# A change to a kernel

A Trainium2 kernel in Tile for eight cores. Each change is traced through the code before it is run; then its result is given, and at the end why.

## The inputs

From the reference program:

~~~python
kernel_name = 'mk_flamingo_gated_d2_seqx_r4_cd4c29'
~~~

The reference program's inputs, by name, type and shape, before any split over the cores:

~~~text
x: bfloat16 [1, 2048, 256]
ctx_1024: bfloat16 [1, 1601, 256]
g_xattn: bfloat16 [2]
g_ffn: bfloat16 [2]
L0_xattn_Wq: bfloat16 [256, 256]
L0_xattn_bq: bfloat16 [256]
L0_xattn_Wkv: bfloat16 [256, 512]
L0_xattn_bkv: bfloat16 [512]
L0_xattn_Wo: bfloat16 [256, 256]
L0_xattn_bo: bfloat16 [256]
L0_ffn_weight: bfloat16 [256, 256]
L0_ffn_bias: bfloat16 [256]
L1_xattn_w_q: bfloat16 [256, 1024]
L1_xattn_w_k: bfloat16 [256, 1024]
L1_xattn_w_v: bfloat16 [256, 1024]
L1_xattn_w_o: bfloat16 [1024, 256]
L1_ffn_router_w: bfloat16 [8, 256]
L1_ffn_w1: bfloat16 [8, 256, 512]
L1_ffn_w2: bfloat16 [8, 512, 256]
~~~

## The kernel

This version passes the check below.

~~~python
import math
import ml_dtypes
import numpy as np
import concourse.bass as bass
from concourse import mybir
BF = mybir.dt.bfloat16
F32 = mybir.dt.float32
ACTF = mybir.ActivationFunctionType
ALU = mybir.AluOpType
AX = mybir.AxisListType
GROUPS = [list(range(8))]
NK = 1601
NKT = 13
NKP = 1664
LAST = NK - 12 * 128
EIGHT = ("core_a", "core_b", "hbm")
def input_shard_spec():
    return {
        "L1_xattn_w_k": (None, EIGHT),
        "L1_xattn_w_v": (None, EIGHT),
    }
def _b(a):
    return np.asarray(a, np.float32).astype(ml_dtypes.bfloat16)
def _pieces(v, n):
    out, rest = [], np.asarray(v, np.float64)
    for _ in range(n):
        p = _b(rest).astype(np.float64)
        out.append(p)
        rest = rest - p
    return out
def _tables():
    slopes = np.asarray([2.0 ** (-8.0 * (h + 1) / 16) for h in range(16)], np.float32)
    s1, s2 = _pieces(slopes, 2)
    ident = np.eye(128)
    u = np.zeros((128, 4, 2, 16))
    mask = np.zeros((128, 2))
    for h in range(16):
        g, r = divmod(h, 4)
        b, j = divmod(r, 2)
        row = 64 * b
        mask[row + 16 * j : row + 16 * j + 16, j] = 0.25
        for ll in range(16):
            u[row + ll, g, j, ll] = s1[h]
            u[row + 16 + ll, g, j, ll] = s2[h]
    kaug = np.zeros((32, NKP))
    j = np.arange(NK)
    hi, lo = (j // 128) * 128, j % 128
    kaug[0, :NK] = kaug[1, :NK] = hi
    kaug[2, :NK] = kaug[3, :NK] = lo
    kaug[4:7, :NK] = 1.0
    iota8 = np.tile(np.arange(8.0), (128, 1))
    static = np.concatenate([ident, u.reshape(128, 128), iota8, mask], axis=1)
    qaug = np.zeros((8, 2, 32, 2, 2, 4, 2, 128))
    dper = np.zeros((8, 128, 128))
    l = np.arange(256)
    jl = np.arange(128)
    for c in range(8):
        ic = np.maximum(8 * l + c - 447, 0).astype(np.float64)
        for h in range(16):
            g, r = divmod(h, 4)
            a = _pieces((s1[h] + s2[h]) * ic, 3)
            rows = [np.full(256, -s1[h]), np.full(256, -s2[h])] * 2 + a
            for i, v in enumerate(rows):
                v = v.reshape(2, 128)
                qaug[c, r // 2, i, 0, :, g, r % 2] = v
                qaug[c, r // 2, i, 1, :, g, r % 2] = -v
        for ll in range(16):
            for row in (ll, 16 + ll, 64 + ll, 80 + ll):
                dper[c, row] = 2.0 * np.minimum(jl - 8 * ll - c - 1, 0)
    return _b(static), _b(kaug), _b(qaug), _b(dper)
S_ID, S_U, S_IO, S_MK, S_W = 0, 128, 256, 264, 266
def _units():
    order = [(0, 0), (1, 0), (0, 3), (0, 1), (0, 2), (1, 3), (1, 1), (1, 2)]
    quads = [(0, t, g, kt) for t, g in order for kt in range(NKT)]
    pairs = [(1, t, p, kt) for t in range(2) for p in range(8) for kt in range(NKT)]
    return [quads[u : u + 2] for u in range(0, len(quads), 2)] + [pairs[u : u + 4] for u in range(0, len(pairs), 4)]
STEP = 1
def kernel(tc, ins, outs):
    nc = tc.nc
    pe, dve, act, pool, sp = nc.tensor, nc.vector, nc.scalar, nc.gpsimd, nc.sync
    static, kaug_np, qaug_np, d_np = _tables()
    c_static = nc.inline_tensor(static, name="c_static")
    c_kaug = nc.inline_tensor(kaug_np, name="c_kaug")
    c_qaug = nc.inline_tensor(qaug_np, name="c_qaug")
    c_d = nc.inline_tensor(d_np, name="c_d")
    x_d, ctx_d, out_d = ins["x"], ins["ctx_1024"], outs[0]
    pid = nc.scalar.partition_id()
    from contextlib import ExitStack
    with ExitStack() as es:
        cp = es.enter_context(tc.sbuf_pool(name="const", bufs=1))
        wk = es.enter_context(tc.sbuf_pool(name="work", bufs=2))
        pp = es.enter_context(tc.sbuf_pool(name="probs", bufs=4))
        ups = es.enter_context(tc.psum_pool(name="units", bufs=3))
        mps = es.enter_context(tc.psum_pool(name="misc", bufs=1))
        acp = es.enter_context(tc.psum_pool(name="accs", bufs=1))
        def T(shape, dt, name, pool_=cp, **kw):
            return pool_.tile(shape, dt, name=name, **kw)
        def M(name, dt=F32):
            return mps.tile([128, 512 if dt == F32 else 1024], dt, name=name, tag="m")
        early = [True]
        def U(name, dt=F32):
            return ups.tile([128, 2, 512 if dt == F32 else 1024], dt, name=name, tag="u")
        def BG(dt=F32):
            return U("bg", dt)[:, 0, :] if early[0] else M("bg", dt)
        def warm(dst, n, w=512, start=True):
            for _ in range(n):
                pe.matmul(
                    dst, zz[:, 0:128], zz[:, 0:w], start=start, stop=True, skip_group_check=True
                )
        cst = T([128, S_W], BF, "cst")
        ctx = cp.tile([128, NKT, 256], BF, name="ctx", tag="ctxy")
        xb = T([128, 2, 256], BF, "xb")
        xv = x_d[0].rearrange("(t p c) d -> p t c d", p=128, c=8)
        dtab = T([128, 128], BF, "dtab")
        qd = cp.tile([128, 2, 2, 4, 2, 128], BF, name="qd", tag="w2")
        k0 = cp.tile([128, 4, NKP], BF, name="k0", tag="k0h")
        zz = T([128, 512], BF, "zz")
        dve.memset(zz[:].bitcast(F32), 0.0)
        def wtile(name, ko, n):
            return T([128, ko, n], BF, "w_" + name)
        def wload(t_, name, eng):
            return eng.dma_start(out=t_[:], in_=ins[name][:, :].rearrange("(k p) n -> p k n", p=128))
        latest, mid_exp = [None], [None]
        def after(inst):
            if latest[0] is not None:
                tc.add_manual_dep(
                    inst if isinstance(inst, mybir.Instruction) else inst.ins, latest[0],
                    mybir.DependencyInfo(mybir.DependencyClass.Sync, mybir.DependencyReason.DATA),
                    reason="paced by the attention units",
                )
            return inst
        wkv = wtile("kv", 2, 512)
        wq = wtile("q", 2, 256)
        wqp, wkp = T([128, 2, 4, 96], BF, "wqp"), T([128, 2, 4, 96], BF, "wkp")
        bqp = T([1, 4, 96], BF, "bqp")
        for padded in (wqp, wkp):
            dve.memset(padded[:], 0.0)
        dve.memset(bqp[:], 0.0)
        def spread(dst, src, eng):
            halves = src.rearrange("p k (g b c) -> p k g b c", g=4, b=2)
            for b in range(2):
                eng(dst[:, :, :, 64 * b : 64 * b + 32], halves[:, :, :, b])
        gts = T([128, 4], BF, "gts")
        dve.memset(gts[:], 0.0)
        tg0 = T([128, 4], F32, "tg0")
        def ctx_load(a, b):
            sp.dma_start(out=ctx[:, a:b, :], in_=ctx_d[0, 128 * a : 128 * b, :].rearrange("(k p) d -> p k d", p=128))
        wkv_d = ins["L0_xattn_Wkv"].rearrange("(k p) n -> p k n", p=128)
        qa_d = c_qaug[bass.ds(pid, 1)].rearrange("o b i s t g r l -> b (o i) s t g (r l)")
        def q_aug(t, g0, g1):
            for b in range(2):
                act.dma_start(
                    out=qd[64 * b + 32 : 64 * b + 64, :, t, g0:g1].rearrange("p s g r l -> p s (g r l)"),
                    in_=qa_d[b][:, :, t, g0:g1].rearrange("i s g f -> i s (g f)"),
                )
        def k_aug(eng, g0, g1):
            for b in range(2):
                eng.dma_start(
                    out=k0[64 * b + 32 : 64 * b + 64, g0:g1, :],
                    in_=c_kaug[:, :].unsqueeze(1).to_broadcast([32, g1 - g0, NKP]),
                )
        ctx_load(0, 4)
        act.dma_start(out=xb[:, 0, :], in_=xv[:, 0, bass.ds(pid, 1), :].rearrange("p o d -> p (o d)"))
        sp.dma_start(out=cst[:], in_=c_static[:, :])
        sp.dma_start(out=wkv[:, :, 0:256], in_=wkv_d[:, :, 0:256])
        wload(wq, "L0_xattn_Wq", sp)
        act.activation(tg0[:], gts[:], ACTF.Exp)
        q_aug(0, 0, 1)
        act.dma_start(out=dtab[:], in_=c_d[bass.ds(pid, 1)].rearrange("o p f -> p (o f)"))
        for b in range(2):
            pool.dma_start(
                out=bqp[:, :, 64 * b : 64 * b + 32],
                in_=ins["L0_xattn_bq"].rearrange("(o g b c) -> o b g c", o=1, g=4, b=2)[:, b],
            )
        k_aug(pool, 0, 1)
        ctx_load(4, 8)
        sp.dma_start(out=wkv[:, :, 256:512], in_=wkv_d[:, :, 256:512])
        ctx_load(8, 12)
        sp.dma_start(out=ctx[0:LAST, 12, :], in_=ctx_d[0, 1536:NK, :])
        ident = cst[:, S_ID : S_ID + 128]
        utab = cst[:, S_U : S_U + 128].rearrange("p (g r l) -> p g r l", g=4, r=2)
        mask = cst[:, S_MK : S_MK + 2]
        iota8 = cst[:, S_IO : S_IO + 8]
        bias = T([1, 512], BF, "bias")
        onesr = T([1, 128], BF, "onesr")
        dve.memset(onesr[:], 1.0)
        mhalf = T([128, 1], F32, "mhalf")
        rcs = T([128, 4, 16], F32, "rcs")
        ones = T([128, 1], BF, "ones")
        dve.memset(ones[:], 1.0)
        flag = T([1, 1], mybir.dt.int32, "flag")
        dve.memset(mhalf[:], -0.5)
        B_O, B_F = 0, 256
        bos = T([1, 512], BF, "bos")
        ctxT = T([128, 2, NKP], BF, "ctxT")
        pool.memset(ctxT[:, :, NK:NKP], 0.0)
        v0 = T([128, NKT, 16, 17], BF, "v0")
        pool.memset(v0[:, :, :, 16:17], 1.0)
        wkl, wvl = wtile("k1", 2, 128), wtile("v1", 2, 128)
        wo0, wf = wtile("o0", 2, 256), wtile("f", 2, 256)
        wq1, wo1 = wtile("q1", 2, 1024), wtile("o1", 8, 256)
        bv = T([128, 2], BF, "bv")
        rwb = T([8, 256], BF, "rwb")
        w1 = cp.tile([128, 8, 2, 512], BF, name="w1", tag="w1")
        w2 = None
        tg = T([128, 4], F32, "tg")
        def late_loads():
            k_aug(sp, 1, 4)
            wload(wkl, "L1_xattn_w_k", sp)
            wload(wvl, "L1_xattn_w_v", sp)
            sp.dma_start(out=bos[:, 0:256], in_=ins["L0_xattn_bo"].rearrange("(o d) -> o d", o=1))
            sp.dma_start(out=bos[:, 256:512], in_=ins["L0_ffn_bias"].rearrange("(o d) -> o d", o=1))
            sp.dma_start(out=bv[:], in_=ins["L0_xattn_bkv"][256:512].rearrange("(k p) -> p k", p=128))
            sp.dma_start(out=gts[:, 0:2], in_=ins["g_xattn"][:].partition_broadcast(128))
            sp.dma_start(out=gts[:, 2:4], in_=ins["g_ffn"][:].partition_broadcast(128))
            wload(wo0, "L0_xattn_Wo", sp)
            sp.dma_start(out=rwb[:], in_=ins["L1_ffn_router_w"][:, :])
            wload(wq1, "L1_xattn_w_q", sp)
            wload(wo1, "L1_xattn_w_o", sp)
        def load_w1():
            after(sp.dma_start(out=w1[:], in_=ins["L1_ffn_w1"].rearrange("e (k p) f -> p e k f", p=128)))
        def load_w2():
            nonlocal w2
            w2 = cp.tile([128, 8, 4, 256], BF, name="w2", tag="w2")
            sp.dma_start(out=w2[:], in_=ins["L1_ffn_w2"].rearrange("e (k p) f -> p e k f", p=128))
        def bias0():
            pool.tensor_copy(bias[0:1, B_F : B_F + 256], bos[:, 256:512])
            psb = BG()
            for k in range(2):
                pe.matmul(psb[0:1, 0:256], bv[:, k : k + 1], wo0[:, k, :], start=k == 0, stop=k == 1)
            dve.tensor_tensor(bias[0:1, B_O : B_O + 256], psb[0:1, 0:256], bos[:, 0:256], ALU.add)
            act.activation(tg[:], gts[:], ACTF.Tanh)
        def ctx_chunk(c):
            kts = range(4 * c, min(4 * c + 4, NKT))
            w = sum(128 if k < 12 else LAST for k in kts)
            split = c == 0
            if not split:
                ps = BG(BF)
            for d in range(2):
                o = 0 if split else 512 * d
                if split:
                    ps = BG(BF)
                for i, k in enumerate(kts):
                    n = 128 if k < 12 else LAST
                    pe.transpose(ps[:, o + i * 128 : o + i * 128 + n], ctx[0:n, k, d * 128 : d * 128 + 128], ident[0:n, 0:n])
                if split:
                    (dve.tensor_copy if d == 0 else act.copy)(ctxT[:, d, 0:w], ps[:, 0:w])
            if not split:
                act.copy(ctxT[:, :, c * 512 : c * 512 + w], ps[:].rearrange("p (d w) -> p d w", d=2)[:, :, 0:w])
        def k0_staged(st, g0, ng, c):
            ps = BG()
            w = min(512, NKP - 512 * c)
            cols = slice(512 * c, 512 * c + w)
            for k in range(2):
                pe.matmul(
                    ps[0 : 64 * ng, 0:w], wkv[:, k, 64 * g0 : 64 * g0 + 64 * ng], ctxT[:, k, cols],
                    start=k == 0, stop=k == 1,
                )
            dve.tensor_copy(st[0 : 64 * ng, cols], ps[0 : 64 * ng, 0:w])
            if c % 2:
                cols = slice(512 * (c - 1), 512 * c + w)
                for i in range(2 * ng):
                    b = 64 * (i % 2)
                    sp.dma_start(out=k0[b : b + 32, g0 + i // 2, cols], in_=st[32 * i : 32 * i + 32, cols])
        def evac(dst, src, on_act):
            (act.copy if on_act else dve.tensor_copy)(dst, src)
        def k0_chunk(g, c, on_act=False):
            ps = BG()
            w = min(512, NKP - 512 * c)
            cols = slice(512 * c, 512 * c + w)
            for k in range(2):
                pe.matmul(ps[0:96, 0:w], wkp[:, k, g], ctxT[:, k, cols], start=k == 0, stop=k == 1)
            evac(k0[0:32, g, cols], ps[0:32, 0:w], on_act)
            evac(k0[64:96, g, cols], ps[64:96, 0:w], False)
        def v0_chunk(i, on_act=False):
            kts = range(2 * i, min(2 * i + 2, NKT))
            ps = BG()
            for n, kt in enumerate(kts):
                for k in range(2):
                    pe.matmul(
                        ps[:, 256 * n : 256 * n + 256], ctxT[:, k, 128 * kt : 128 * kt + 128], wkv[:, k, 256:512],
                        start=k == 0, stop=k == 1,
                    )
            n = len(kts)
            evac(
                v0[:, 2 * i : 2 * i + n, :, 0:16],
                ps[:, 0 : 256 * n].rearrange("p (n h d) -> p n h d", n=n, h=16),
                on_act,
            )
        def rstd_of(mv, name):
            ve = wk.tile([128, 1], F32, name=name + "ve")
            dve.tensor_scalar(ve[:], mv[:, 1:2], 1e-5, None, ALU.add)
            rs = wk.tile([128, 1], F32, name=name + "rs")
            pool.tensor_tensor(rs[:], ve[:], mhalf[:], ALU.pow)
            return rs
        def ln_stats(x_ap, name):
            st = wk.tile([128, 6], F32, name=name + "st")
            after(dve.bn_stats(st[:], x_ap))
            mv = wk.tile([128, 2], F32, name=name + "mv")
            dve.bn_aggr(mv[:], st[:])
            return mv, rstd_of(mv, name)
        def ln_apply(x_ap, ms, name, dt=BF):
            xn = wk.tile([128, 256], dt, name=name + "xn")
            dve.tensor_scalar(xn[:], x_ap, ms[0][:, 0:1], ms[1][:], ALU.subtract, ALU.mult)
            return xn
        def transposed(src, n, name, ps=None, out=None, i0=0):
            if out is None:
                out = wk.tile([128, n, 128], BF, name=name)
            if ps is None:
                ps = M(name + "p", BF)
            for i in range(n):
                pe.transpose(ps[:, 128 * i : 128 * i + 128], src[:, 128 * (i0 + i) : 128 * (i0 + i) + 128], ident)
            dve.tensor_copy(out[:, i0 : i0 + n, :], ps[:, 0 : 128 * n].rearrange("p (n w) -> p n w", n=n))
            return out
        def keep(gen, box):
            box.append((yield from gen))
        def run(gen):
            for _ in gen:
                pass
        X = [T([128, 256], F32, f"x_{t}") for t in range(2)]
        def q0_group(ps, xT, t, g, eng=None):
            o = ps[0:96, 0:128]
            for k in range(2):
                pe.matmul(o, wqp[:, k, g], xT[:, k, :], start=k == 0, stop=False)
            pe.matmul(o, bqp[:, g], onesr[:], start=False, stop=True)
            for b in range(2):
                rows = slice(64 * b, 64 * b + 32)
                dve.tensor_tensor(
                    qd[rows, 0, t, g], o[rows].unsqueeze(1).to_broadcast([32, 2, 128]),
                    mask[rows].unsqueeze(2).to_broadcast([32, 2, 128]), ALU.mult,
                )
            for b in range(2):
                rows = slice(64 * b, 64 * b + 32)
                (eng or pool).tensor_copy(qd[rows, 1, t, g], qd[rows, 0, t, g])
        def q0_proj(t):
            ms = ln_stats(xb[:, t, :], "l0")
            yield 1
            xn = ln_apply(xb[:, t, :], ms, "l0")
            yield 1
            xT = transposed(xn, 2, f"xT0{t}")
            yield 1
            for g in (0, 3, 1, 2):
                q0_group(M("q0p"), xT, t, g)
                yield 1
        def score0(t, g, kt, dst):
            l0, l1 = 128 * t, 128 * t + 128
            x0, x1 = 16 * kt + 56, 16 * kt + 72
            cx0, cx1 = max(x0, l0), min(x1, l1)
            re = min(max(x1, l0), l1)
            for b in range(2):
                rows = slice(64 * b, 64 * b + 64)
                ops = []
                lhs = k0[rows, g, 128 * kt : 128 * kt + 128]
                if re > l0:
                    ops.append((lhs, qd[rows, 0, t, g, :, 0 : re - l0], l0, re))
                if re < l1:
                    ops.append((lhs, qd[rows, 1, t, g, :, re - l0 :], re, l1))
                if cx1 > cx0:
                    ops.append((dtab[rows, :], utab[rows, g, :, cx0 - x0 : cx1 - x0], cx0, cx1))
                for i, (a, q, c0, c1) in enumerate(ops):
                    pe.matmul(
                        dst[:, b, :, c0 - l0 : c1 - l0], a, q, start=i == 0, stop=i == len(ops) - 1,
                        skip_group_check=len(ops) > 1,
                    )
        def score1(t, p, kt, dst):
            pe.matmul(dst, k1[:, p, 128 * kt : 128 * kt + 128], q1d[t][:, p], start=True, stop=True)
        def attend(tasks):
            accs = {}
            def pv(h):
                unit, pt, width = h
                flat = pt[:].rearrange("p b w -> p (b w)")
                while unit:
                    layer, t, p, kt = unit.pop(0)
                    s = width - len(unit) - 1
                    nh, dh = (4, 16) if layer == 0 else (2, 64)
                    dd = dh + 1
                    if kt == 0:
                        accs[0] = acp.tile([128, 512], F32, name="acc", tag="acc")[:, 0 : nh * dd]
                    rows = 128 if kt < 12 else LAST
                    for b in range(nh):
                        v = v0[0:rows, kt, nh * p + b, :] if layer == 0 else v1[0:rows, p, kt, b, :]
                        c = 128 * (4 * (b // 2) + 2 * s + b % 2 if layer == 0 else nh * s + b)
                        pe.matmul(
                            accs[0][:, dd * b : dd * b + dd],
                            flat[0:rows, c : c + 128],
                            v,
                            start=kt == 0 and b == 0,
                            stop=kt == NKT - 1,
                            skip_group_check=True,
                        )
                    if kt == NKT - 1:
                        av = accs[0].rearrange("p (b d) -> p b d", b=nh)
                        rc = rcs[:, 2 * layer + t, nh * p : nh * p + nh].unsqueeze(2)
                        dve.reciprocal(rc, av[:, :, dh:dd])
                        dve.tensor_tensor(
                            OO[layer][t][:, nh * p : nh * p + nh, :], av[:, :, 0:dh], rc.to_broadcast([128, nh, dh]), ALU.mult
                        )
                        return False
                return True
            bg, chains = [], []
            def chain_step():
                if chains and next(chains[0], 0) == 0:
                    chains.pop(0)
            def fill(i):
                unit = units[i]
                ps = U("un")
                flat = ps[:].rearrange("p b w -> p (b w)")
                n = 1024 * len(unit) // (4 if unit[0][0] else 2)
                for s, (layer, t, p, kt) in enumerate(unit):
                    if layer == 0:
                        score0(
                            t, p, kt, ps[:, :, 256 * s : 256 * s + 256].rearrange("p b (r l) -> p b r l", r=2)
                        )
                    else:
                        score1(t, p, kt, flat[:, 256 * s : 256 * s + 256].rearrange("p (r l) -> p r l", r=2))
                pt = pp.tile([128, 2, 512], BF, name="pt", tag="pt")
                latest[0] = act.activation(pt[:].rearrange("p b w -> p (b w)")[:, 0:n], flat[:, 0:n], ACTF.Exp).ins.name
                held.append((list(unit), pt, len(unit)))
                if i == 84:
                    mid_exp[0] = latest[0]
            held = []
            units = _units()
            i = 0
            while i < len(units):
                step = STEP if i >= 6 else 1
                early[0] = i < 7
                n0 = len(held)
                for j in range(i, min(i + step, len(units))):
                    fill(j)
                    for f in tasks.get(("mid", j), []):
                        f()
                    bg += tasks.get(("bg", j), [])
                    if ("chain", j) in tasks:
                        chains.append(tasks["chain", j])
                extra = []
                if bg:
                    extra.append(bg.pop(0))
                if chains:
                    extra.append(chain_step)
                if bg and step == 2:
                    extra.append(bg.pop(0))
                if chains and step == 2:
                    extra.append(chain_step)
                if i < 6:
                    n0 = max(0, len(held) - (3 if i < 4 else 2))
                while n0:
                    if pv(held[0]):
                        held.pop(0)
                        n0 -= 1
                    if extra:
                        extra.pop(0)()
                for f in extra:
                    f()
                i += step
            for h in held:
                while not pv(h):
                    pass
            assert not bg and not chains
        def guard_flag():
            ok = wk.tile([128, 64], F32, name="ok")
            r = rcs[:].rearrange("p a h -> p (a h)")
            dve.tensor_scalar(ok[:], r, 1e18, None, ALU.is_le)
            dve.scalar_tensor_tensor(ok[:], r, 1e-24, ok[:], ALU.is_ge, ALU.mult)
            okm = wk.tile([128, 1], BF, name="okm")
            dve.tensor_reduce(okm[:], ok[:], AX.X, ALU.min)
            ps = M("okp")
            pe.matmul(ps[0:1, 0:1], okm[:], ones[:], start=True, stop=True)
            dve.tensor_scalar(flag[:], ps[0:1, 0:1], 127.5, None, ALU.is_lt)
        def safe_attention(layer, t, O):
            dd = 17 if layer == 0 else 65
            dh = dd - 1
            for h in range(16):
                S = cp.tile([128, NKP], F32, name="S", tag="w1")
                p, b = divmod(h, 2)
                for lo, hi in ((0, 1024), (1024, NK)):
                    if layer == 0:
                        g, r = divmod(h, 4)
                        rows = slice(64 * (r // 2), 64 * (r // 2) + 64)
                        qs = [qd[rows, i, t, g, r % 2, :] for i in range(2)]
                        kk = k0[rows, g, :]
                    else:
                        qs, kk = [q1d[t][:, p, b, :]], k1[:, p, :]
                    for n, q in enumerate(qs):
                        ps = U("un")
                        for i in range(2):
                            c0, c1 = lo + 512 * i, min(lo + 512 * i + 512, hi)
                            pe.matmul(ps[:, i, 0 : c1 - c0], q, kk[:, c0:c1], start=True, stop=True)
                        flat = ps[:].rearrange("p b w -> p (b w)")[:, 0 : hi - lo]
                        if n == 0:
                            dve.tensor_copy(S[:, lo:hi], flat)
                        else:
                            dve.tensor_tensor(S[:, lo:hi], flat, S[:, lo:hi], ALU.min)
                nm = wk.tile([128, 1], F32, name="nm")
                dve.tensor_reduce(nm[:], S[:, 0:NK], AX.X, ALU.max, negate=True)
                acc = M("acc")
                for i, (lo, hi) in enumerate(((0, 1024), (1024, NK))):
                    P = pp.tile([128, 2, 512], BF, name="pt", tag="pt")
                    Pf = P[:].rearrange("p b w -> p (b w)")
                    act.activation(Pf[:, 0 : hi - lo], S[:, lo:hi], ACTF.Exp, bias=nm[:, 0:1])
                    ps = U("un", BF)
                    PT = pp.tile([128, 2, 512], BF, name="pt", tag="pt")
                    kts = range(8 * i, min(8 * i + 8, NKT))
                    for kt in kts:
                        n = 128 if kt < 12 else LAST
                        c = 128 * (kt - 8 * i)
                        pe.transpose(ps[0:n, 0, c : c + 128], Pf[:, c : c + n], ident)
                    PTf = PT[:].rearrange("p b w -> p (b w)")
                    full = 1024 if i == 0 else 512
                    dve.tensor_copy(PTf[:, 0:full], ps[:, 0, 0:full])
                    if i == 1:
                        dve.tensor_copy(PTf[0:LAST, 512:640], ps[0:LAST, 0, 512:640])
                    for kt in kts:
                        n = 128 if kt < 12 else LAST
                        c = 128 * (kt - 8 * i)
                        v = v0[0:n, kt, h, :] if layer == 0 else v1[0:n, p, kt, b, :]
                        pe.matmul(acc[:, 0:dd], PTf[0:n, c : c + 128], v, start=kt == 0, stop=kt == NKT - 1)
                rc = wk.tile([128, 1], F32, name="src")
                dve.reciprocal(rc[:], acc[:, dh:dd])
                dve.tensor_scalar(O[:, h, :], acc[:, 0:dh], rc[:, 0:1], None, ALU.mult)
        def safe_path():
            nonlocal k0, w1, w2, qd
            latest[0] = None
            k0 = cp.tile([128, 4, NKP], BF, name="k0", tag="k0h")
            qd = cp.tile([128, 2, 2, 4, 2, 128], BF, name="qd", tag="w2")
            k_aug(sp, 0, 4)
            for t in range(2):
                q_aug(t, 0, 4)
            for g in range(4):
                for c in range(4):
                    k0_chunk(g, c)
            for t in range(2):
                run(q0_proj(t))
                safe_attention(0, t, O0[t])
                run(out_proj0(t, O0[t]))
                run(ffn0(t))
                run(q1_proj(t))
                safe_attention(1, t, O1[t])
                run(out_proj1(t, O1[t]))
            w1 = cp.tile([128, 8, 2, 512], BF, name="w1", tag="w1")
            sp.dma_start(out=w1[:], in_=ins["L1_ffn_w1"].rearrange("e (k p) f -> p e k f", p=128))
            load_w2()
            for t in range(2):
                box = []
                run(keep(route(t), box))
                xT, lg = box[0]
                we = gates(lg)
                for e in range(8):
                    ph = M("upa")
                    up(e, xT, ph)
                    hT = pp.tile([128, 2, 512], BF, name="pt", tag="pt")
                    act.activation(hT[:, e % 2, :], ph[:], ACTF.Gelu)
                    down(t, e, hT, we)
        def out_proj0(t, O):
            oT = transposed(O[:].rearrange("p h d -> p (h d)"), 2, "oT0")
            yield 1
            ps = M("o0p")
            for k in range(2):
                pe.matmul(ps[:, 0:256], oT[:, k, :], wo0[:, k, :], start=k == 0, stop=False)
            pe.matmul(ps[:, 0:256], onesr[:], bias[:, B_O : B_O + 256], start=False, stop=True)
            dve.scalar_tensor_tensor(X[t][:], ps[:, 0:256], tg[:, 0:1], xb[:, t, :], ALU.mult, ALU.add)
        def mx(src, n, name):
            f = 256 * n
            nb = 8 * n
            am = wk.tile([128, nb], F32, name=name + "am")
            s3 = src.rearrange("p (b k) -> p b k", k=32)
            dve.tensor_reduce(am[:], s3, AX.X, ALU.max, apply_absolute_value=True)
            sc = wk.tile([128, nb], F32, name=name + "sc")
            dve.tensor_scalar(sc[:], am[:], 1.0 / 7.5, 1e-30, ALU.mult, ALU.max)
            iv = wk.tile([128, nb], F32, name=name + "iv")
            dve.reciprocal(iv[:], sc[:])
            v = wk.tile([128, f], F32, name=name + "v")
            v3 = v[:].rearrange("p (b k) -> p b k", k=32)
            dve.tensor_tensor(v3, s3, iv[:].unsqueeze(2).to_broadcast([128, nb, 32]), ALU.mult)
            m2 = wk.tile([128, f], F32, name=name + "m2")
            I32 = mybir.dt.int32
            dve.tensor_scalar(m2[:].bitcast(I32), v[:].bitcast(I32), 0x7F800000, None, ALU.bitwise_and)
            dve.tensor_scalar(m2[:], m2[:], 1.0, 1.5 * 2.0**20, ALU.max, ALU.mult)
            dve.scalar_tensor_tensor(v[:], v[:], -(2.0**-20), m2[:], ALU.add, ALU.add)
            yield 1
            dve.tensor_tensor(v[:], v[:], m2[:], ALU.subtract)
            o = wk.tile([128, f], BF, name=name + "o")
            dve.tensor_tensor(
                o[:].rearrange("p (b k) -> p b k", k=32), v3, sc[:].unsqueeze(2).to_broadcast([128, nb, 32]), ALU.mult
            )
            return o
        wdT = T([128, 2, 256], BF, "wdT")
        def ffn_weight():
            wd = []
            for o in range(2):
                wd.append((yield from mx(wf[:, o, :], 1, "mx")))
                yield 1
            ps = M("wdp", BF)
            for o in range(2):
                for i in range(2):
                    pe.transpose(
                        ps[:, 256 * i + 128 * o : 256 * i + 128 * o + 128],
                        wd[o][:, 128 * i : 128 * i + 128],
                        ident,
                    )
            dve.tensor_copy(wdT[:], ps[:, 0:512].rearrange("p (i o) -> p i o", i=2))
        def ffn0(t):
            ms = ln_stats(X[t][:], "l1")
            yield 1
            xn = ln_apply(X[t][:], ms, "l1", F32)
            xd = yield from mx(xn[:], 1, "mx")
            yield 1
            xT = transposed(xd, 2, "xT1")
            yield 1
            ps = M("f0p")
            for k in range(2):
                pe.matmul(ps[:, 0:256], xT[:, k, :], wdT[:, k, :], start=k == 0, stop=False)
            pe.matmul(ps[:, 0:256], onesr[:], bias[:, B_F : B_F + 256], start=False, stop=True)
            dve.scalar_tensor_tensor(X[t][:], ps[:, 0:256], tg[:, 2:3], X[t][:], ALU.mult, ALU.add)
        q1d = [T([128, 8, 2, 128], BF, f"q1d{t}") for t in range(2)]
        def q1_zero(t):
            after(pool.memset(q1d[t][0:64, :, 1, :], 0.0))
            after(pool.memset(q1d[t][64:128, :, 0, :], 0.0))
        def q1_proj(t):
            ms = ln_stats(X[t][:], "l2")
            yield 1
            xn = ln_apply(X[t][:], ms, "l2")
            yield 1
            xT = transposed(xn, 2, "xT2")
            yield 1
            for half in range(2):
                ps = M("q1p")
                for i in range(4):
                    p = 4 * half + i
                    for k in range(2):
                        pe.matmul(
                            ps[:, 128 * i : 128 * i + 128], wq1[:, k, 128 * p : 128 * p + 128], xT[:, k, :],
                            start=k == 0, stop=k == 1,
                        )
                for b in range(2):
                    rows = slice(64 * b, 64 * b + 64)
                    dve.tensor_scalar(
                        q1d[t][rows, 4 * half : 4 * half + 4, b, :],
                        ps[rows, :].rearrange("p (i l) -> p i l", i=4), 0.125, None, ALU.mult,
                    )
                if half == 0:
                    yield 1
        def out_proj1(t, O):
            oT = transposed(O[:].rearrange("p h d -> p (h d)"), 8, "oT1")
            yield 1
            ps = M("o1p")
            for k in range(8):
                pe.matmul(ps[:, 0:256], oT[:, k, :], wo1[:, k, :], start=k == 0, stop=k == 7)
            dve.scalar_tensor_tensor(X[t][:], ps[:, 0:256], tg[:, 1:2], X[t][:], ALU.mult, ALU.add)
        rwT = T([128, 2, 8], BF, "rwT")
        def router_weight():
            ps = M("rwp", BF)
            for k in range(2):
                pe.transpose(ps[:, 16 * k : 16 * k + 8], rwb[:, 128 * k : 128 * k + 128], ident[0:8, 0:8])
            dve.tensor_copy(rwT[:], ps[:, 0:32].rearrange("p (k e) -> p k e", k=2)[:, :, 0:8])
        y = [T([128, 256], BF, f"y_{t}") for t in range(2)]
        hpre = cp.tile([128, 8, 512], BF, name="hpre", tag="k0h")
        def route(t):
            ms = ln_stats(X[t][:], "l3")
            yield 1
            xn = ln_apply(X[t][:], ms, "l3")
            yield 1
            xT = transposed(xn, 2, "xT3")
            yield 1
            return xT, router(xT)
        def router(xT):
            ps = M("lgp")
            for k in range(2):
                pe.matmul(ps[:, 0:8], xT[:, k, :], rwT[:, k, :], start=k == 0, stop=k == 1)
            lg = wk.tile([128, 8], F32, name="lg")
            dve.tensor_copy(lg[:], ps[:, 0:8])
            return lg
        def gates(lg):
            mx8 = wk.tile([128, 8], F32, name="mx8")
            ix8 = wk.tile([128, 8], mybir.dt.uint32, name="ix8")
            dve.max_with_indices(mx8[:], ix8[:], lg[:])
            ixf = wk.tile([128, 2], F32, name="ixf")
            dve.tensor_copy(ixf[:], ix8[:, 0:2])
            df = wk.tile([128, 1], F32, name="df")
            dve.tensor_tensor(df[:], mx8[:, 0:1], mx8[:, 1:2], ALU.subtract)
            th = wk.tile([128, 1], F32, name="th")
            act.activation(th[:], df[:], ACTF.Tanh, scale=0.5)
            ww = wk.tile([128, 2], F32, name="ww")
            dve.tensor_scalar(ww[:, 0:1], th[:], 0.5, 0.5, ALU.mult, ALU.add)
            dve.tensor_scalar(ww[:, 1:2], th[:], -0.5, 0.5, ALU.mult, ALU.add)
            dve.tensor_scalar(ww[:], ww[:], tg[:, 3:4], None, ALU.mult)
            wa = wk.tile([128, 8], F32, name="wa")
            dve.tensor_scalar(wa[:], iota8, ixf[:, 0:1], ww[:, 0:1], ALU.is_equal, ALU.mult)
            we = wk.tile([128, 8], F32, name="we")
            dve.tensor_scalar(we[:], iota8, ixf[:, 1:2], ww[:, 1:2], ALU.is_equal, ALU.mult)
            dve.tensor_tensor(we[:], we[:], wa[:], ALU.add)
            return we
        def up(e, xT, dst):
            for f in range(4):
                for k in range(2):
                    pe.matmul(
                        dst[:, 128 * f : 128 * f + 128], w1[:, e, k, 128 * f : 128 * f + 128], xT[:, k, :],
                        start=k == 0, stop=k == 1,
                    )
        def down(t, e, hT, we):
            pw = M("w2p") if e % 2 else acp.tile([128, 512], F32, name="acc", tag="acc")
            for f in range(4):
                pe.matmul(pw[:, 0:256], hT[:, e % 2, 128 * f : 128 * f + 128], w2[:, e, f, :], start=f == 0, stop=f == 3)
            dst = X[t][:] if e < 7 else y[t][:]
            dve.scalar_tensor_tensor(dst, pw[:, 0:256], we[:, e : e + 1], X[t][:], ALU.mult, ALU.add)
        k1 = T([128, 8, NKP], BF, "k1")
        v1 = T([128, 8, NKT, 2, 65], BF, "v1")
        kst = cp.tile([128, NKP], BF, name="kst", tag="k1m")
        kst3 = cp.tile([128, NKP], BF, name="kst3", tag="v1m")
        k1m = [None]
        v1m = None
        def k1_part(c):
            nonlocal v1m
            if c == 0:
                v1m = cp.tile([128, NKT, 2, 65], BF, name="v1m", tag="v1m")
                pool.memset(v1m[:, :, :, 64:65], 1.0)
                k1m[0] = cp.tile([128, NKP], BF, name="k1m", tag="k1m")
            ps = BG()
            a, b = 512 * c, min(512 * c + 512, NKP)
            for k in range(2):
                pe.matmul(ps[:, 0 : b - a], wkl[:, k, :], ctxT[:, k, a:b], start=k == 0, stop=k == 1)
            dve.tensor_copy(k1m[0][:, a:b], ps[:, 0 : b - a])
        def v1_part(i):
            kts = range(4 * i, min(4 * i + 4, NKT))
            ps = BG()
            for n, kt in enumerate(kts):
                for k in range(2):
                    pe.matmul(
                        ps[:, 128 * n : 128 * n + 128], ctxT[:, k, 128 * kt : 128 * kt + 128], wvl[:, k, :],
                        start=k == 0, stop=k == 1,
                    )
            n = len(kts)
            dve.tensor_copy(
                v1m[:, 4 * i : 4 * i + n, :, 0:64],
                ps[:, 0 : 128 * n].rearrange("p (i b d) -> p i b d", b=2, d=64),
            )
        def exchange():
            with tc.collective(replica_groups=GROUPS, shared_outs=[k1[:], v1[:]], sems=2) as cc:
                i0 = cc.remote_dma_broadcast_einops(k1[:], k1m[0][:], remote_sem=cc.sems[0], repeat="R p f -> S p R f")
                v1f = v1[:].rearrange("p r k b d -> p r (k b d)")
                i1 = cc.remote_dma_broadcast_einops(
                    v1f, v1m[:].rearrange("p k b d -> p (k b d)"), remote_sem=cc.sems[1], repeat="R p f -> S p R f"
                )
                cc.wait_inc(cc.sems[0], i0, acquire=[k1[:]])
                cc.wait_inc(cc.sems[1], i1, acquire=[v1[:]])
        O0 = [T([128, 16, 16], BF, f"O0{t}") for t in range(2)]
        O1 = [T([128, 16, 64], BF, f"O1{t}") for t in range(2)]
        OO = [O0, O1]
        ET = mybir.EngineType
        with tc.manual_schedule(engines={ET.Activation}):
            wm = U("wm")
            spread(wkp, wkv[:, :, 0:256], dve.tensor_copy)
            spread(wqp, wq[:], dve.tensor_copy)
            warm(wm[:, 0, :], 5)
            st0 = wk.tile([128, 6], F32, name="l0st")
            dve.bn_stats(st0[:], xb[:, 0, :])
            mv0 = wk.tile([128, 2], F32, name="l0mv")
            dve.bn_aggr(mv0[:], st0[:])
            ms = (mv0, rstd_of(mv0, "l0"))
            ctx_chunk(0)
            warm(wm[:, 0, :], 2)
            act.dma_start(out=xb[:, 1, :], in_=xv[:, 1, bass.ds(pid, 1), :].rearrange("p o d -> p (o d)"))
            q_aug(0, 1, 4)
            q_aug(1, 0, 4)
            k0_chunk(0, 0, True)
            xT0 = transposed(ln_apply(xb[:, 0, :], ms, "l0"), 2, "xT00")
            ctx_chunk(1)
            q0_group(M("q0p"), xT0, 0, 0, dve)
            late_loads()
            st = {}
            def moe_a():
                st["xT"], st["lg"] = yield from route(0)
                yield 1
                st["we"] = gates(st["lg"])
                for e in range(8):
                    ph = M("upa")
                    up(e, st["xT"], ph)
                    dve.tensor_copy(hpre[:, e, :], ph[:])
                    yield 1
            def chain(*gens):
                for g in gens:
                    yield from g
            nop = lambda: None
            K = lambda c: (lambda: k0_chunk(0, c))
            V = lambda i, a=False: (lambda: v0_chunk(i, a))
            Q = lambda c: (lambda: k0_staged(kst, 1, 2, c))
            K3 = lambda c: (lambda: k0_staged(kst3, 3, 1, c))
            KV = lambda i: [lambda: k1_part(i), lambda: v1_part(i)]
            G = lambda g: (lambda: q0_group(M("q0p"), xT0, 0, g))
            C = lambda c: (lambda: ctx_chunk(c))
            tasks = {
                ("mid", 0): [K(1), V(0, True)],
                ("mid", 1): [C(2), V(1)],
                ("mid", 2): [K(2), V(2, True)],
                ("mid", 3): [C(3), V(3)],
                ("mid", 4): [K(3), V(4, True)],
                ("mid", 5): [V(5)],
                ("mid", 6): [V(6)],
                ("chain", 2): q0_proj(1),
                ("bg", 5): [K3(c) for c in range(4)] + [G(3), Q(0), Q(1), Q(2), Q(3), G(1)]
                + [f for i in range(4) for f in KV(i)][:4] + [G(2)]
                + [f for i in range(4) for f in KV(i)][4:] + [exchange, bias0, router_weight],
                ("mid", 16): [lambda: after(wload(wf, "L0_ffn_weight", sp))],
                ("mid", 28): [lambda: q1_zero(0), lambda: q1_zero(1)],
                ("chain", 26): ffn_weight(),
                ("chain", 35): chain(out_proj0(0, O0[0]), ffn0(0), q1_proj(0)),
                ("bg", 53): [load_w1, load_w2],
                ("chain", 54): chain(out_proj0(1, O0[1]), ffn0(1), q1_proj(1)),
                ("chain", 80): chain(out_proj1(0, O1[0]), moe_a()),
            }
            attend(tasks)
            we_a = st["we"]
            ha = []
            for j in range(4):
                hT = pp.tile([128, 2, 512], BF, name="pt", tag="pt")
                act.activation(hT[:], hpre[:, 2 * j : 2 * j + 2, :], ACTF.Gelu)
                ha.append(hT)
            guard_flag()
            run(out_proj1(1, O1[1]))
            ms = ln_stats(X[1][:], "l3")
            for e in range(4):
                down(0, e, ha[e // 2], we_a)
            xn = ln_apply(X[1][:], ms, "l3")
            xT = transposed(xn, 2, "xT3")
            hb = []
            def up_b(j):
                ph = U("upb")
                for e in (2 * j, 2 * j + 1):
                    up(e, xT, ph[:, e % 2, :])
                hT = pp.tile([128, 2, 512], BF, name="pt", tag="pt")
                act.activation(hT[:], ph[:], ACTF.Gelu)
                hb.append(hT)
            lg = router(xT)
            we = gates(lg)
            up_b(0)
            for e in (4, 5):
                down(0, e, ha[e // 2], we_a)
            up_b(1)
            for e in (6, 7):
                down(0, e, ha[e // 2], we_a)
            for e in range(8):
                if e in (0, 2):
                    up_b(e // 2 + 2)
                down(1, e, hb[e // 2], we)
            bad = nc.values_load(flag[:], min_val=0, max_val=1)
            with tc.If(bad > 0, preferred_fallthrough_block=False):
                safe_path()
            yy = cp.tile([128, 2, 8, 256], BF, name="yall", tag="ctxy")
            yall = [yy[:, t] for t in range(2)]
            with tc.collective(replica_groups=GROUPS, shared_outs=yall, sems=2) as cc:
                latest[0] = mid_exp[0]
                for one in cc.barrier_signals:
                    after(one)
                for t in range(2):
                    inc = cc.remote_dma_broadcast_einops(yall[t], y[t][:], remote_sem=cc.sems[t], repeat="R p f -> S p R f")
                    cc.wait_inc(cc.sems[t], inc, acquire=[yall[t]])
            for t in range(2):
                sp.dma_start(
                    out=out_d[0, 1024 * t : 1024 * t + 1024, :].rearrange("(p r) d -> p r d", r=8), in_=yall[t]
                )
~~~

## The check

Each version is built for the chip and then run in the instruction-level simulator with its race detector on. The run must end, and the outputs must be finite and agree with the reference within bounds. A version can fail by a data race, a semaphore race, a deadlock, NaN or inf, wrong values, a read of memory that it has not written, or a refusal by the build. The simulator fills memory that was never written with NaN and refuses most reads of bytes that still belong to an earlier tile. Tile gives a tile its slot at its first write; tiles of one tag take their slots in the order in which the code first writes them, while other ready work may be reordered; a deadlock over slots is found when the kernel is built.

## Change 1, to the kernel above

~~~diff
--- before.py
+++ after.py
@@ -272,19 +272,21 @@
                 pe.matmul(ps[0:96, 0:w], wkp[:, k, g], ctxT[:, k, cols], start=k == 0, stop=k == 1)
             evac(k0[0:32, g, cols], ps[0:32, 0:w], on_act)
             evac(k0[64:96, g, cols], ps[64:96, 0:w], False)
-        def v0_chunk(i, on_act=False):
-            kts = range(2 * i, min(2 * i + 2, NKT))
+        def v0_chunk(g0, ng, i, on_act=False):
+            m = 8 // ng
+            kts = range(m * i, min(m * i + m, NKT))
+            w = 64 * ng
             ps = BG()
             for n, kt in enumerate(kts):
                 for k in range(2):
                     pe.matmul(
-                        ps[:, 256 * n : 256 * n + 256], ctxT[:, k, 128 * kt : 128 * kt + 128], wkv[:, k, 256:512],
-                        start=k == 0, stop=k == 1,
+                        ps[:, w * n : w * n + w], ctxT[:, k, 128 * kt : 128 * kt + 128],
+                        wkv[:, k, 256 + 64 * g0 : 256 + 64 * g0 + w], start=k == 0, stop=k == 1,
                     )
             n = len(kts)
             evac(
-                v0[:, 2 * i : 2 * i + n, :, 0:16],
-                ps[:, 0 : 256 * n].rearrange("p (n h d) -> p n h d", n=n, h=16),
+                v0[:, m * i : m * i + n, 4 * g0 : 4 * g0 + 4 * ng, 0:16],
+                ps[:, 0 : w * n].rearrange("p (n h d) -> p n h d", n=n, d=16),
                 on_act,
             )
         def rstd_of(mv, name):
@@ -781,24 +783,22 @@
                     yield from g
             nop = lambda: None
             K = lambda c: (lambda: k0_chunk(0, c))
-            V = lambda i, a=False: (lambda: v0_chunk(i, a))
+            V = lambda g, n, i, a=False: (lambda: v0_chunk(g, n, i, a))
             Q = lambda c: (lambda: k0_staged(kst, 1, 2, c))
             K3 = lambda c: (lambda: k0_staged(kst3, 3, 1, c))
             KV = lambda i: [lambda: k1_part(i), lambda: v1_part(i)]
             G = lambda g: (lambda: q0_group(M("q0p"), xT0, 0, g))
             C = lambda c: (lambda: ctx_chunk(c))
             tasks = {
-                ("mid", 0): [K(1), V(0, True)],
-                ("mid", 1): [C(2), V(1)],
-                ("mid", 2): [K(2), V(2, True)],
-                ("mid", 3): [C(3), V(3)],
-                ("mid", 4): [K(3), V(4, True)],
-                ("mid", 5): [V(5)],
-                ("mid", 6): [V(6)],
+                ("mid", 0): [K(1), V(0, 1, 0, True)],
+                ("mid", 1): [C(2)],
+                ("mid", 2): [K(2)],
+                ("mid", 3): [C(3)],
+                ("mid", 4): [K(3), V(0, 1, 1, True)],
                 ("chain", 2): q0_proj(1),
-                ("bg", 5): [K3(c) for c in range(4)] + [G(3), Q(0), Q(1), Q(2), Q(3), G(1)]
-                + [f for i in range(4) for f in KV(i)][:4] + [G(2)]
-                + [f for i in range(4) for f in KV(i)][4:] + [exchange, bias0, router_weight],
+                ("bg", 4): [K3(c) for c in range(4)] + [V(3, 1, 0), V(3, 1, 1), G(3)] + [Q(c) for c in range(4)]
+                + [V(1, 2, i) for i in range(4)] + [G(1), G(2)]
+                + [f for i in range(4) for f in KV(i)] + [exchange, bias0, router_weight],
                 ("mid", 16): [lambda: after(wload(wf, "L0_ffn_weight", sp))],
                 ("mid", 28): [lambda: q1_zero(0), lambda: q1_zero(1)],
                 ("chain", 26): ffn_weight(),
~~~

### Trace

1. The diff, hunk by hunk.
   - `v0_chunk(g0, ng, i, on_act)`: `m = 8 // ng` key tiles per call and `w = 64 * ng` columns per tile. It touches one PSUM tile from `BG()`, `wkv` columns from `256 + 64 * g0`, and `v0` heads `4 * g0 : 4 * g0 + 4 * ng`.
   - `V` gains the arguments `g, n`.
   - `mid` 0 to 6: only group 0's values remain, at `mid` 0 and `mid` 4. The old `V` calls at 1, 2, 3, 5 and 6 go.
   - The background list moves from 5 to 4 and is reordered. It gains `V(3, 1, ·)` twice and `V(1, 2, i)` four times. `G(1)` and `G(2)` now follow those, and the eight `KV` pieces follow `G(2)`.

2. Shapes in `v0_chunk`. With `ng = 1`, m = 8 and w = 64, so i = 0 covers kt 0 to 7 (512 fp32, one 2 KiB bank) and i = 1 covers kt 8 to 12 (320 columns). With `ng = 2`, m = 4 and w = 128, so i = 0..3 cover kt 0-3, 4-7, 8-11 and 12. The source `"p (n h d) -> p n h d", n=n, d=16` gives h = 4 or 8, which equals `4 * ng`. Head h sits in `wkv` columns 256 + 16h, so group g0 begins at 256 + 64·g0, as coded. Groups 0, 3 and 1+2 together fill all sixteen heads. Shapes agree.

3. PSUM flags. Each n runs `start=k == 0, stop=k == 1` back to back on disjoint columns of one bank. The Trainium skill's PSUM page says a first matmul clears written-bits over the whole bank without clearing data. A finished pair therefore keeps its numbers, and the next pair overwrites and then adds in its own columns. The evacuating engines are ScalarE or VectorE, both able to read PSUM.

4. Are the operands of group 0's values ready? `V(0, 1, 0, True)` at `mid` 0 reads `ctxT` columns 0 to 1023. `ctx_chunk(0)` and `ctx_chunk(1)` both precede `attend(tasks)`. `V(0, 1, 1, True)` at `mid` 4 reads columns 1024 to 1663: `C(2)` at 1 writes 1024-1535, `C(3)` at 3 writes 1536-1600, and `pool.memset(ctxT[:, :, NK:NKP], 0.0)` writes the rest.

5. Does a `pv` read group 0's `v0` too early? Held counts: at i = 3, `len(held) - 3` = 1, so unit 0 is consumed. At i = 4, four are held and units 1 and 2 go. At i = 5, unit 3 goes (kt 6, 7). Unit 4 (kt 8, 9) goes at i = 6, after `mid` 4. All of kt 0-7 came from `mid` 0. Closed by `("mid", 4): [K(3), V(0, 1, 1, True)]`.

6. Timetable of the background list. In one trip, `fill(j)` runs first, then `bg += tasks.get(("bg", j), [])`, then `if bg: extra.append(bg.pop(0))`. A second pop needs `step == 2`, and `STEP = 1`. So item n is issued at i = 4 + n, after `fill(4 + n)`:
   - `K3(0..3)`: i = 4 to 7.
   - `V(3,1,0)`, `V(3,1,1)`: 8, 9.
   - `G(3)`: 10.
   - `Q(0..3)`: 11 to 14.
   - `V(1,2,0..3)`: 15 to 18.
   - `G(1)`: 19. `G(2)`: 20.
   - `KV` pieces: 21 to 28. `exchange` 29, `bias0` 30, `router_weight` 31.

7. Consumers of each group. `order` is (0,0), (1,0), (0,3), (0,1), (0,2), and so on, 13 quads each, two per unit.
   - (1,0) is quads 13-25, first in unit 6 (quads 12 and 13). `q0_proj(1)` steps at i = 2, 3, 4, 5, and the g = 0 step is at i = 5, before `fill(6)`.
   - (0,3) is quads 26-38, first in unit 13. `K3` ended at 7, `G(3)` was at 10, and values were at 8 and 9.
   - (0,1) is quads 39-51. Unit 19 is `quads[38:40]`, that is (0,3,12) and (0,1,0).
   - (0,2) starts at quad 52, unit 26. `G(2)` at 20 is early enough.

8. Does `G(1)` come before `fill(19)`? `fill(19)` calls `score0(0, 1, 0, ...)`. There t = 0 gives l0 = 0, l1 = 128, x0 = 56, x1 = 72 and re = 72. It emits matmuls with `qd[rows, 0, t, g, :, 0 : re - l0]` and `qd[rows, 1, t, g, :, re - l0 :]`, rows 0-63 and then 64-127. `G(1)` is popped in the same trip i = 19 but is called later, from `extra.pop(0)()` or `for f in extra: f()`. So the code writes the read first and the write second.

9. Could another writer have filled those bytes? `qd` has three kinds of writer. `q_aug(0, 1, 4)` fills rows 32-63 and 96-127 for t = 0, g 1..3. `q0_group(..., xT0, 0, 0, dve)` and `G(3)` fill groups 0 and 3 of t = 0. `q0_proj(1)` fills only t = 1. No memset touches `qd`. Rows 0-31 and 64-95 at t = 0, g = 1, for both s = 0 and s = 1, therefore have no writer until `G(1)`.

10. Could Tile move `G(1)` ahead of the read? Dependencies follow the written order, so the VectorE write in `G(1)` becomes a write after the matmul's read and waits for it. That ordering also excludes a data race on these bytes. The earlier code issued `G(1)` at i = 5 + 9 = 14, five trips before the read; now four `V(1, 2, i)` calls and two `V(3, 1, ·)` calls stand in front of it.

11. How it would surface. `qd` is the first tile of tag `w2` in a one-buffer pool, so no earlier tile of that tag owned the bytes. They are never-written memory, NaN-filled in the simulator. The matmul of unit 19 consumes them; if it went on, `Exp` would give NaN probabilities for head group 1 at kt 0, and the accumulator would stay NaN.

12. Remaining places.
    - k0 of group 1: `Q(1)` and `Q(3)` at 12 and 14 issue their DMAs before `fill(19)`.
    - Values of groups 1 and 2: 15 to 18, while unit 19 is consumed at i = 20.
    - `kst` and `kst3` give way to `k1m` and `v1m` at 21, after `Q(3)` and `K3(3)`.
    - `exchange` at 29 follows the last `KV` piece at 28 and precedes layer 1, which begins at unit 52.
    - `assert not bg and not chains` holds. `BG()` at i = 4 takes a `units` slot, as the `mid` tasks there also do, and each is evacuated at once.

13. Weighing. The value chunks are sound, but `G(1)` falls one trip late on every schedule. Unit 19 reads query rows of group 1 that nothing has written. No race, deadlock or build refusal is found ahead of it. The forecast is a read of never-written memory, with NaN as the close alternative name for the same event.

Verdict before the run: it reads memory that it has not written, or goes out of bounds (chance of passing: 3 in 100).

### Result

The version read memory that it had not written, or went out of bounds.

~~~text
concourse.bass_interp.WorkerFailure: Worker process crashed during simulation: 1 (exit code 1), 2 (exit code 1), 3 (exit code 1), 4 (exit code 1), 5 (exit code 1), 6 (exit code 1), 7 (exit code 1), 8 (exit code 1)
Worker 1 raised RuntimeError: Attempt to read data for sbuf tensor qd_118 (id: 10) accessed memory that's partially uninitialized
(The other workers' errors are in this exception's `raised`, and on stderr.)
~~~

## Trying a fix

Step 8 found it and step 9 excluded other writers: the uninitialized part of `qd_118` is the group 1 query rows, read by `fill(19)` before `G(1)` on workers 1 to 8. `G(1)` must be issued by trip 18; only its list position is wrong.

~~~diff
--- before.py
+++ after.py
@@ -798,5 +798,5 @@
                 ("chain", 2): q0_proj(1),
                 ("bg", 4): [K3(c) for c in range(4)] + [V(3, 1, 0), V(3, 1, 1), G(3)] + [Q(c) for c in range(4)]
-                + [V(1, 2, i) for i in range(4)] + [G(1), G(2)]
+                + [G(1)] + [V(1, 2, i) for i in range(4)] + [G(2)]
                 + [f for i in range(4) for f in KV(i)] + [exchange, bias0, router_weight],
                 ("mid", 16): [lambda: after(wload(wf, "L0_ffn_weight", sp))],
~~~

`G(1)` now runs at trip 15, four trips before `fill(19)`. The four `V(1, 2, i)` calls slip to trips 16 to 19, while unit 19 is consumed at 20, so its values are written. `G(2)` stays at 20, before unit 26, and every later item keeps its trip. The list length and tile counts are unchanged. The remaining risk is a second fault hidden by the first, such as a slot deadlock or a race; none is found in the code. Chance of passing: 93 in 100.

The patched version passed the check.

The pass confirms that `G(1)` at trip 15 comes early enough and that no fault the check can see was hidden behind it; the patched version was not run on a chip. It is a cure, since the query rows are written before their first reader. The regrouped value chunks stay; the four `V(1, 2, i)` run one trip later. The try says "on workers 1 to 8": all eight crashed, but only Worker 1's error is printed.

## Why change 1 failed

A background item is written in the trip that pops it, after that trip's `fill`, so it must be popped at least one trip before the first `fill` that reads its output. This comes from the order of `fill(j)` and the `extra` calls in `attend`. Before the change, `G(1)` ran in trip 14, ahead of `fill(19)`, the first to read the group 1 queries; the change put it in trip 19, after that fill.

A chip would be harmed too (not run): by the code, a score matmul would take whatever bytes lay in SBUF.

The trace in hindsight. The forecast was right. Steps 6 to 9 decided it and hold. The word "partially" in the message fits steps 9 and 11: by the code the augmented rows were filled and the others not. The pass of the patched version supports, in the simulator, steps 2 to 5 on the regrouped `v0_chunk` and step 12 on the rest of the list, though no run tested those hunks alone.

To carry over. When a list popped one item per trip is lengthened or reordered, recount each producer's trip against the first trip whose `fill` reads its output. A producer popped in the same trip as its reader is too late if the fill is issued first.
